# A change to a kernel

A Trainium2 kernel in raw Bass. Each change is traced through the code before it is run; then its result is given, and at the end why.

## The inputs

From the reference program:

~~~python
kernel_name = 'mk_adj_preln_d2_adj_r2_6b5831'
~~~

The reference program's inputs, by name, type and shape:

~~~text
x: float32 [128, 128, 256]
adj: int32 [128, 128, 128]
L0_gnn_W: float32 [256, 256]
L0_gnn_a: float32 [512, 1]
L1_gnn_attn_w: float32 [3, 512]
L1_gnn_attn_b: float32 [3]
L1_gnn_W1: float32 [3, 256, 1024]
L1_gnn_b1: float32 [3, 1024]
L1_gnn_W2: float32 [3, 1024, 256]
L1_gnn_b2: float32 [3, 256]
L1_gnn_g1: float32 [3, 256]
L1_gnn_beta1: float32 [3, 256]
L1_gnn_g2: float32 [3, 256]
L1_gnn_beta2: float32 [3, 256]
~~~

## The kernel

This version passes the check below. Parts that the changes do not touch are left out, as marked.

~~~python
from contextlib import ExitStack
import concourse.bass as bass
from concourse import mybir
F32 = mybir.dt.float32
F32R = mybir.dt.float32r
BF16 = mybir.dt.bfloat16
I32 = mybir.dt.int32
ALU = mybir.AluOpType
ACT = mybir.ActivationFunctionType
P = 128
D = 256
G = 4
B = 128
NG = B // G
L = 3
HID = 4 * D
MC = HID // P
DC = D // P
TOPK_ROUNDS = 2
EPS = 1e-5
SLOPE = 0.2
OFF = -2.0 ** 100
RISE = 4.0
FIRST_STEADY, LAST_STEADY = 5, NG - 6
class At:
    def __init__(self, i, a, b):
        self.i, self.a, self.b = i, a, b
    def __mod__(self, c):
        assert c == 2 and self.a % 2 == 0
        return self.b % 2
    def __add__(self, c):
        return At(self.i, self.a, self.b + c)
    def __sub__(self, c):
        return self + (-c)
    def __mul__(self, c):
        return At(self.i, self.a * c, self.b * c)
    def value(self):
        return self.i * self.a + self.b
def peeled(i, n):
    return isinstance(i, int) and i == n
def value(n):
    return n.value() if isinstance(n, At) else n
def here(k):
    return isinstance(k, At) or 0 <= k < NG
UNITS = sorted(((k, l) for k in range(NG) for l in range(L)), key=lambda u: L * u[0] + (L + 1) * u[1])
def seq(k, l):
    if isinstance(k, At):
        return k * L + ((L + 1) * l - L)
    return UNITS.index((k, l))
def earlier(k, l):
    return 0 if peeled(k, 0) else seq(k - 1, l) + 1
def before_last(k, l):
    return seq(k, l) - 1 if isinstance(k, At) else max(seq(k, l) - 1, 0)
def ht_at(k, l):
    return k % 2 if isinstance(k, At) else (seq(k, l) + 1) % 2
def a_at(k, l, m):
    return ((L + 1) * l * MC + m) % 3 if isinstance(k, At) else (seq(k, l) * MC + m) % 3
def ready(k, l):
    return k + 1 if l == 0 else k * 2 + 2
def chunks_before(k, l, m):
    c = seq(k, l) * MC + m
    return c - 2 if isinstance(k, At) else max(c - 2, 0)
def some(n):
    return isinstance(n, At) or n > 0
def settle(eng, held, n):
    if isinstance(n, At):
        eng.sem_inc(held, 1)
def build_program(nc, x, adj, W0, a0, attn_w, attn_b, W1, b1, W2, b2, g1, be1, g2, be2, out):
    ctx = ExitStack()
    with ctx:
        def sb(name, shape, dt=F32):
            return ctx.enter_context(nc.sbuf_tensor(name, [P] + shape, dt))
        def bank(name):
            return ctx.enter_context(nc.psum_tensor(name, [P, 512], F32))
        def sem(name):
            return ctx.enter_context(nc.semaphore(name))
        def flat(ap):
            return ap.rearrange("p a n -> p (a n)")
        w1_hi = sb("w1_hi", [L, DC, HID], F32R)
        w1_lo = sb("w1_lo", [L, DC, HID], F32R)
        w2_hi = sb("w2_hi", [L, MC, D], F32R)
        w2_lo = sb("w2_lo", [L, MC, D], F32R)
# ... lines 83 to 95 left out
        ident = sb("ident", [P])
        minus_half, minus_one, eps_col = (sb(n, [G]) for n in ("minus_half", "minus_one", "eps_col"))
        X = sb("X", [L, G, D])
        H = sb("H", [L, G, D])
        ht_hi = sb("ht_hi", [2, DC, G * P], F32R)
        ht_lo = sb("ht_lo", [2, DC, G * P], F32R)
        A = sb("A", [3, G * P])
# ... lines 103 to 105 left out
        U = sb("U", [G, P])
# ... lines 107 to 121 left out
        def stats_of(name):
            return dict(six=sb(name + "_six", [G, 6]), mv=sb(name + "_mv", [G, 2]), ve=sb(name + "_ve", [G]),
                        nm=sb(name + "_nm", [G]), rstd=sb(name + "_rstd", [G]), nmr=sb(name + "_nmr", [G]))
# ... lines 125 to 127 left out
        nmax, den, rden = (sb("a_" + n, [G]) for n in ("nmax", "den", "rden"))
        e0 = sb("e0", [2, G])
        znmax, zden, zrden = (sb("z_" + n, [G]) for n in ("nmax", "den", "rden"))
        top = sb("top", [TOPK_ROUNDS, G, 8])
        w0_stage = el[:]
        w1_stage = X[:, 1:3].rearrange("p l g d -> p (l g d)").rearrange("p (c n) -> p c n", c=DC)
        w2_stage = H[:, 1:3].rearrange("p l g d -> p (l g d)").rearrange("p (c n) -> p c n", c=MC)
        b2_row = A[:].rearrange("p a n -> p (a n)")[:, 0:L * D]
        a0_row = U[:].rearrange("p g m -> p (g m)").rearrange("p (j d) -> p j d", j=2)
        ps_mm = [bank("ps_mm0"), bank("ps_mm1")]
        ps_ff = [bank("ps_ff0"), bank("ps_ff1")]
        ps_s, ps_ag, ps_ht, ps_0 = bank("ps_s"), bank("ps_ag"), bank("ps_ht"), bank("ps_0")
        mask_park = nc.dram_tensor("mask_park", [NG, P, G * P], BF16, kind="Internal").ap()
        s = {}
        for name in (
            "cols_in", "rows_in", "wij_in", "w0_in", "w0_hi_made", "w0_split", "a0_in", "wa_summed", "wa_turned", "wa_made", "w1_hi_made", "bb_made", "w1_biased", "b1_made", "w1_split", "w2_hi_made", "w2_split",
            "const_made", "ident_zero", "hold_vector", "hold_sync", "hold_pool",
            "adj_in", "mask_parked", "mask_made", "adj_sum", "x1_out", "out_added",
            "xst_six", "xst_mv", "xst_ve", "xst_rstd", "xst_nmr", "x_norm",
            "e0_made", "e0_turned", "z_leaky", "z_masked", "z_maxed", "z_exped",
            "z_rden_made", "z_top1", "z_rest", "z_top2", "z_kept", "z_turned", "pt0_made", "z_mixed", "mix_hi_made", "mix_split", "z_agg",
            "z_out_made", "elu_exped", "elu_plus", "elu_minus", "x1_made",
            "rst_six", "rst_mv", "rst_ve", "rst_rstd", "rst_nmr",
            "sij_made", "sib_made", "sj_turned", "scores_leaky", "masked", "maxed", "exped", "rden_made", "p_turned", "pt_made",
            "agg_made", "y1_made",
# ... lines 153 to 168 left out
        LOW_ON_VECTOR = [1, 3, 5, 7]
        LOW_ON_GPSIMD = [m for m in range(MC) if m not in LOW_ON_VECTOR]
        def row(ap, n):
            return ap.rearrange("(o n) -> o n", o=1).to_broadcast([P, n])
        def schedule(opening, iteration, closing, eng):
            opening()
            for i in range(FIRST_STEADY, LAST_STEADY + 1):
                iteration(i)
            closing()
        block = ctx.enter_context(nc.Block())
        @block.sync
        def _(sp):
            def load_w1(l):
                if l:
                    sp.wait_ge(s["w1_split"], l)
                sp.dma_start(w1_stage, W1[l].rearrange("(c p) n -> p c n", p=P)).then_inc(s_w1[l], 16)
            def load_w2(l):
                if l:
                    sp.wait_ge(s["w2_split"], l)
                sp.dma_start(w2_stage, W2[l].rearrange("(c p) n -> p c n", p=P)).then_inc(s_w2[l], 16)
            def load_a0():
                sp.dma_start(a0_row, row(a0.rearrange("n o -> (n o)"), 2 * D).rearrange("p (j d) -> p j d", j=2)).then_inc(s["a0_in"], 16)
            def load_w0():
                sp.dma_start(w0_stage, W0.rearrange("(c p) n -> p c n", p=P)).then_inc(s["w0_in"], 16)
            def load_wij():
                sp.dma_start(wij_row[:].rearrange("p a b c -> p (a b c)"), row(attn_w.rearrange("l n -> (l n)"), L * 2 * D)).then_inc(s["wij_in"], 16)
                sp.dma_start(b_att[:], row(attn_b, L)).then_inc(s["wij_in"], 16)
            def load_rows():
                for dst, src in ((flat(g1_row[:]), g1), (flat(bb_row[:]), be1), (b2_row, b2), (flat(g2_row[:]), g2), (flat(be2_row[:]), be2)):
                    sp.dma_start(dst, row(src.rearrange("l n -> (l n)"), L * D)).then_inc(s["rows_in"], 16)
            def load_cols():
                with nc.allow_non_contiguous_dma(reason="three short columns, once"):
                    sp.dma_start(g1_col[:], g1.rearrange("l (c p) -> p l c", p=P)).then_inc(s["cols_in"], 16)
                    sp.dma_start(be1_col[:], be1.rearrange("l (c p) -> p l c", p=P)).then_inc(s["cols_in"], 16)
                    sp.dma_start(b1_col[:], b1.rearrange("l (c p) -> p l c", p=P)).then_inc(s["cols_in"], 16)
            def load_x(k):
                if not here(k):
                    return
                if not (peeled(k, 0) or peeled(k, 1)):
                    sp.wait_ge(s["elu_plus"], value(k * 2 - 2))
                    settle(sp, s["hold_sync"], k * 2 - 2)
                sp.dma_start(xr[:, k % 2], x_g[value(k)]).then_inc(s_xin[k % 2], 16)
            def load_adj(k):
                if not here(k):
                    return
                if not peeled(k, 0):
                    sp.wait_ge(s["mask_made"], value(k * 2))
                    settle(sp, s["hold_sync"], k * 2)
                sp.dma_start(adj_sb[:], adj_g[value(k)]).then_inc(s["adj_in"], 16)
            def park_mask(k):
                if not here(k):
                    return
                sp.wait_ge(s["mask_made"], value(k * 2 + 2))
                settle(sp, s["hold_sync"], k * 2 + 2)
                sp.dma_start(mask_park[value(k)], mask_out[:].rearrange("p g m -> p (g m)")).then_inc(s["mask_parked"], 16)
            def store_x1(k):
                if not here(k):
                    return
                sp.wait_ge(s["x1_made"], value(k * 2 + 2))
                settle(sp, s["hold_sync"], k * 2 + 2)
                sp.dma_start(out_g[value(k)], x1[:]).then_inc(s["x1_out"], 16)
            def load_mask(k, l):
                if not here(k):
                    return
                sp.wait_ge(s["mask_parked"], value(k * 16 + 16))
                settle(sp, s["hold_sync"], k * 16 + 16)
                if not peeled(k, 0):
                    sp.wait_ge(s["masked"], value(seq(k - 1, l) + 1))
                    settle(sp, s["hold_sync"], seq(k - 1, l) + 1)
                sp.dma_start(mask_in[:, l].rearrange("p g m -> p (g m)"), mask_park[value(k)]).then_inc(s_mask[l], 16)
            def opening():
                load_x(0)
                load_adj(0)
                load_w0()
                load_a0()
                load_w1(0)
                load_w2(0)
                load_wij()
                load_cols()
                load_x(1)
                load_rows()
                load_w1(1)
                load_adj(1)
                park_mask(0)
                load_mask(0, 0)
                park_mask(1)
                load_w1(2)
                load_w2(1)
                load_mask(0, 1)
                load_x(2)
                store_x1(0)
                load_adj(2)
                load_w2(2)
                store_x1(1)
                load_mask(1, 0)
                load_x(3)
                park_mask(2)
                load_adj(3)
                load_mask(2, 0)
                load_mask(1, 1)
                park_mask(3)
                load_adj(4)
                load_mask(0, 2)
                store_x1(2)
                load_x(4)
                load_mask(2, 1)
                park_mask(4)
                load_adj(5)
                load_x(5)
                load_mask(3, 0)
                park_mask(5)
                store_x1(3)
                load_mask(1, 2)
                store_x1(4)
                load_adj(6)
                load_mask(4, 0)
                load_adj(7)
                load_mask(3, 1)
                load_mask(5, 0)
                load_x(6)
                load_mask(4, 1)
                load_mask(2, 2)
                load_mask(3, 2)
                park_mask(6)
                store_x1(5)
                load_x(7)
                load_x(8)
            def iteration(i):
                load_mask(i + 1, 0)
                load_adj(i + 3)
                load_mask(i, 1)
                load_mask(i - 1, 2)
                park_mask(i + 2)
                store_x1(i + 1)
                load_x(i + 4)
# ... lines 304 to 333 left out
        def _(pool):
            pool.memset(ident[:], 0.0).then_inc(s["ident_zero"], 1)
            pool.wait_ge(s["ident_zero"], 1)
            pool.affine_select(out=ident[:], in_=ident[:], compare_op=ALU.not_equal, fill=1.0, base=0,
                               pattern=[[-1, P]], channel_multiplier=1).then_inc(s["const_made"], 1)
            pool.memset(minus_half[:], -0.5).then_inc(s["const_made"], 1)
            pool.memset(minus_one[:], -1.0).then_inc(s["const_made"], 1)
# ... lines 341 to 352 left out
            def x_coefs(k):
                if not here(k):
                    return
                if peeled(k, 0):
                    pool.wait_ge(s["const_made"], 4)
                coefs("x", k, s["x_norm"])
            def r_coefs(k):
                if not here(k):
                    return
                coefs("r", k, s_x[0])
            def h_coefs(k, l):
                if not here(k):
                    return
                coefs("h", seq(k, l), s["h_norm"])
            def y_coefs(k, l):
                if not here(k):
                    return
                coefs("y", seq(k, l), s["y_norm"])
# ... lines 371 to 385 left out
            def h_bias(k, l, half):
                if not here(k):
                    return
                two = slice(2 * half, 2 * half + 2)
                if peeled(k, 0) and l == 0:
                    pool.wait_ge(s["bb_made"], 1)
                pool.wait_ge(s_scaled[l], value(k * 2 + half + 1))
                pool.tensor_tensor(H[:, l, two], H[:, l, two], bb_row[:, l:l + 1, :].to_broadcast([P, 2, D]),
                                   ALU.add).then_inc(s_res[l], 1)
            def a_low(k, l, m):
                if not here(k):
                    return
                at, free = a_at(k, l, m), chunks_before(k, l, m)
                pool.wait_ge(s["a_hi_made"], value(seq(k, l) * MC + m + 1))
                if some(free):
                    pool.wait_ge(s["mm2_made"], value(free))
                pool.tensor_tensor(a_lo[:, at], A[:, at], a_hi[:, at].bitcast(F32), ALU.subtract).then_inc(s["a_lo_gpsimd"], 1)
            def y_scale(k, l, half):
                if not here(k):
                    return
                two = slice(2 * half, 2 * half + 2)
                pool.wait_ge(s["y_norm"], value(seq(k, l) + 1))
                pool.tensor_tensor(H[:, l, two], H[:, l, two], g2_row[:, l:l + 1, :].to_broadcast([P, 2, D]),
                                   ALU.mult).then_inc(s_yscaled[l], 1)
# ... lines 410 to 424 left out
            def add_out(k):
                if not here(k):
                    return
                pool.wait_ge(s["y_final"], value(k * 2 + 2))
                settle(pool, s["hold_pool"], k)
                pool.wait_ge(s["x1_out"], value(k * 16 + 16))
                settle(pool, s["hold_pool"], k)
                pool.dma_start(out_g[value(k)], H[:, L - 1], accum_op=ALU.add).then_inc(s["out_added"], 16)
# ... lines 433 to 932 left out
        def _(act):
            def w1_high(l):
                act.wait_ge(s_w1[l], 16)
                if l == 0:
                    act.wait_ge(s["cols_in"], 16 * 3)
                for d in range(DC):
                    last = act.activation(w1_hi[:, l, d], w1_stage[:, d], ACT.Identity, scale=g1_col[:, l, d:d + 1])
                last.then_inc(s["w1_hi_made"], 1)
            def w2_high(l):
                act.wait_ge(s_w2[l], 16)
                act.activation(w2_hi[:, l], w2_stage, ACT.Copy).then_inc(s["w2_hi_made"], 1)
            def gelu(k, l, m):
                if not here(k):
                    return
                c, free = seq(k, l) * MC + m, chunks_before(k, l, m)
                if peeled(k, 0) and m == 0:
                    act.wait_ge(s["b1_made"], l + 1)
                    act.wait_ge(s["bb_made"], 1)
                act.wait_ge(s["mm1_made"], value(c + 1))
                if some(free):
                    act.wait_ge(s["mm2_made"], value(free))
                act.activation(A[:, a_at(k, l, m)], ps_mm[m % 2][:], ACT.Gelu,
                               bias=b1_col[:, l, m:m + 1]).then_inc(s["gelu_made"], 1)
            def a_high(k, l, m):
                if not here(k):
                    return
                c, at = seq(k, l) * MC + m, a_at(k, l, m)
                act.wait_ge(s["gelu_made"], value(c + 1))
                act.activation(a_hi[:, at], A[:, at], ACT.Copy).then_inc(s["a_hi_made"], 1)
            def norm(name, n, dst, src, func, done):
                st = stats[name]
                act.wait_ge(s[name + "st_nmr"], value(n + 1))
                for g in range(G):
                    last = act.activation(dst(g), src(g), func, bias=st["nmr"][:, g:g + 1], scale=st["rstd"][:, g:g + 1])
                last.then_inc(done, 1)
            def y_norm(k, l):
                if not here(k):
                    return
                norm("y", seq(k, l), lambda g: H[:, l, g], lambda g: H[:, l, g], ACT.Identity, s["y_norm"])
            def h_norm(k, l):
                if not here(k):
                    return
                norm("h", seq(k, l), lambda g: X[:, l, g], lambda g: X[:, l, g], ACT.Identity, s["h_norm"])
            def r_norm(k):
                if not here(k):
                    return
                if not peeled(k, 0):
                    act.wait_ge(s["h_turned"], value(earlier(k, 0) * 2))
                    act.wait_ge(s_scaled[0], value(k * 2))
                norm("r", k, lambda g: X[:, 0, g], lambda g: x1[:, g], ACT.Relu, s_x[0])
            def x0_norm(k):
                if not here(k):
                    return
                if some(k):
                    act.wait_ge(s["z_mixed"], value(k * 2))
                norm("x", k, lambda g: hn0[:, g], lambda g: xr[:, k % 2, g], ACT.Relu, s["x_norm"])
# ... lines 989 to 1009 left out
            def p_copy(k, l):
                if not here(k):
                    return
                n = seq(k, l)
                act.wait_ge(s["p_turned"], value(n + 1))
                if some(n):
                    act.wait_ge(s["agg_made"], value(n * 2))
                act.activation(pt[:], ps_s[:], ACT.Copy).then_inc(s["pt_made"], 1)
            def ht_high(k, l, d):
                if not here(k):
                    return
                act.wait_ge(s["h_turned"], value(seq(k, l) * 2 + d + 1))
                if some(before_last(k, l)):
                    act.wait_ge(s["mm1_made"], value(before_last(k, l) * MC))
                act.activation(ht_hi[:, ht_at(k, l), d], ps_ht[:], ACT.Copy).then_inc(s["ht_hi_made"], 1)
            def w0_high():
                act.wait_ge(s["w0_in"], 16)
                act.activation(w0_hi[:], w0_stage, ACT.Copy).then_inc(s["w0_hi_made"], 1)
            def wa_copy():
                act.wait_ge(s["wa_turned"], 1)
                act.activation(wa_row[:, 0], ps_0[:, 0:D], ACT.Copy, scale=RISE)
                act.activation(wa_row[:, 1], ps_0[:, D:2 * D], ACT.Copy).then_inc(s["wa_made"], 1)
            def mix_high(k, half):
                if not here(k):
                    return
                n = k * 2 + half
                act.wait_ge(s["z_mixed"], value(n + 1))
                if some(n):
                    act.wait_ge(s["z_agg"], value(n))
                act.activation(flat(mix_hi[:]), ps_0[:], ACT.Copy).then_inc(s["mix_hi_made"], 1)
            def z_leaky(k):
                if not here(k):
                    return
                act.wait_ge(s["e0_turned"], value(k + 1))
                if some(k):
                    act.wait_ge(s["z_turned"], value(k))
                for g in range(G):
                    last = act.activation(U0[:, g], ps_0[:, g * P:(g + 1) * P], ACT.Relu, bias=e0[:, 0, g:g + 1], scale=RISE)
                last.then_inc(s["z_leaky"], 1)
            def z_exps(k):
                if not here(k):
                    return
                act.wait_ge(s["z_maxed"], value(k + 1))
                if some(k):
                    act.wait_ge(s["z_rden_made"], value(k))
                for g in range(G):
                    last = act.activation(U0[:, g], U0[:, g], ACT.Exp, bias=znmax[:, g:g + 1], scale=-1.0, accum_out=zden[:, g:g + 1])
                last.then_inc(s["z_exped"], 1)
            def z_copy(k):
                if not here(k):
                    return
                act.wait_ge(s["z_turned"], value(k + 1))
                if some(k):
                    act.wait_ge(s["z_mixed"], value(k * 2))
                act.activation(pt0, ps_0[:], ACT.Copy).then_inc(s["pt0_made"], 1)
            def elu_exp(k, half):
                if not here(k):
                    return
                n, two = k * 2 + half, slice(2 * half, 2 * half + 2)
                act.wait_ge(s["z_out_made"], value(n + 1))
                if some(n):
                    act.wait_ge(s["x1_made"], value(n))
                act.activation(flat(el[:]), flat(x1[:, two]), ACT.Exp).then_inc(s["elu_exped"], 1)
            def opening():
                x0_norm(0)
                wa_copy()
                z_leaky(0)
                w0_high()
                z_exps(0)
                w1_high(0)
                z_copy(0)
                w2_high(0)
                mix_high(0, 0)
                elu_exp(0, 0)
                mix_high(0, 1)
                x0_norm(1)
                elu_exp(0, 1)
                z_leaky(1)
                w1_high(1)
                r_norm(0)
                z_exps(1)
                leaky(0, 0)
                exps(0, 0)
                p_copy(0, 0)
                z_copy(1)
                mix_high(1, 0)
                w2_high(1)
                h_norm(0, 0)
                ht_high(0, 0, 0)
                mix_high(1, 1)
                elu_exp(1, 0)
                ht_high(0, 0, 1)
                x0_norm(2)
                gelu(0, 0, 0)
                a_high(0, 0, 0)
                gelu(0, 0, 1)
                a_high(0, 0, 1)
                gelu(0, 0, 2)
                a_high(0, 0, 2)
                elu_exp(1, 1)
                w1_high(2)
                gelu(0, 0, 3)
                gelu(0, 0, 4)
                a_high(0, 0, 3)
                a_high(0, 0, 4)
                w2_high(2)
                gelu(0, 0, 5)
                a_high(0, 0, 5)
                gelu(0, 0, 6)
                a_high(0, 0, 6)
                gelu(0, 0, 7)
                a_high(0, 0, 7)
                r_norm(1)
                z_leaky(2)
                leaky(1, 0)
                exps(1, 0)
# ... lines 1126 to 1943 left out
        def _(dve):
            stt, tt, ts = dve.scalar_tensor_tensor, dve.tensor_tensor, dve.tensor_scalar
            def w1_low(l):
                dve.wait_ge(s["w1_hi_made"], l + 1)
                dve.wait_ge(s["w1_biased"], l + 1)
                for d in range(DC):
                    last = stt(out=w1_lo[:, l, d], in0=w1_stage[:, d], scalar=g1_col[:, l, d:d + 1],
                               in1=w1_hi[:, l, d].bitcast(F32), op0=ALU.mult, op1=ALU.subtract)
                last.then_inc(s["w1_split"], 1)
            def w2_low(l):
                dve.wait_ge(s["w2_hi_made"], l + 1)
                tt(w2_lo[:, l], w2_stage, w2_hi[:, l].bitcast(F32), ALU.subtract).then_inc(s["w2_split"], 1)
            def bias_rows():
                dve.wait_ge(s["rows_in"], 16 * 5)
                tt(flat(bb_row[:]), flat(bb_row[:]), b2_row, ALU.add).then_inc(s["bb_made"], 1)
            def bias_cols(l):
                dve.wait_ge(s["w1_biased"], l + 1)
                tt(b1_col[:, l], b1_col[:, l], ps_ff[1 - l % 2][:, l * MC:(l + 1) * MC], ALU.add).then_inc(s["b1_made"], 1)
            def moments(name, n, src):
                st, short = stats[name], name + "st_"
                if some(n):
# ... lines 1965 to 1974 left out
            def x_moments(k):
                if not here(k):
                    return
                dve.wait_ge(s_xin[k % 2], value((k - k % 2) * 8 + 16))
                moments("x", k, lambda g: xr[:, k % 2, g])
            def r_moments(k):
                if not here(k):
                    return
                dve.wait_ge(s["x1_made"], value(k * 2 + 2))
                moments("r", k, lambda g: x1[:, g])
            def masks(k):
                if not here(k):
                    return
                dve.wait_ge(s["adj_in"], value(k * 16 + 16))
                if peeled(k, 0):
                    dve.wait_ge(s["const_made"], 4)
                else:
                    dve.wait_ge(s["z_masked"], value(k))
                    dve.wait_ge(s["mask_parked"], value(k * 16))
                ts(mask0[:], adj_sb[:], 0.0, OFF, ALU.is_le, ALU.mult).then_inc(s["mask_made"], 1)
                tt(adj_sb[:], adj_sb[:], ident[:].rearrange("p (o m) -> p o m", o=1).to_broadcast([P, G, P]),
                   ALU.add).then_inc(s["adj_sum"], 1)
                dve.wait_ge(s["adj_sum"], value(k + 1))
                ts(mask_out[:], adj_sb[:], 0.0, OFF, ALU.is_le, ALU.mult).then_inc(s["mask_made"], 1)
            def w0_low():
                dve.wait_ge(s["w0_hi_made"], 1)
                tt(w0_lo[:], w0_stage, w0_hi[:].bitcast(F32), ALU.subtract).then_inc(s["w0_split"], 1)
            def wa_sums():
                dve.wait_ge(s["w0_in"], 16)
                dve.wait_ge(s["a0_in"], 16)
                for j in range(2):
                    for c in range(DC):
                        last = dve.tensor_tensor_reduce(
                            out=junk0[j][:, c].bitcast(BF16), in0=w0_stage[:, c], in1=a0_row[:, j], scale=1.0, scalar=0.0,
                            op0=ALU.mult, op1=ALU.add, accum_out=wa_col[:, j, c:c + 1])
                last.then_inc(s["wa_summed"], 1)
            def e0_scores(k):
                if not here(k):
                    return
                if peeled(k, 0):
                    dve.wait_ge(s["wa_made"], 1)
                dve.wait_ge(s["x_norm"], value(k + 1))
                settle(dve, s["hold_vector"], k + 1)
                if some(k):
                    dve.wait_ge(s["z_leaky"], value(k))
                settle(dve, s["hold_vector"], k)
                for g in range(G):
                    for j in range(2):
                        last = dve.tensor_tensor_reduce(
                            out=junk0[j][:, g].bitcast(BF16), in0=hn0[:, g], in1=wa_row[:, j], scale=1.0, scalar=0.0,
                            op0=ALU.mult, op1=ALU.add, accum_out=e0[:, j, g:g + 1])
                last.then_inc(s["e0_made"], 1)
            def z_mask(k):
                if not here(k):
                    return
                dve.wait_ge(s["z_leaky"], value(k + 1))
                dve.wait_ge(s["mask_made"], value(k * 2 + 1))
                tt(flat(U0[:]), flat(U0[:]), flat(mask0[:]), ALU.add).then_inc(s["z_masked"], 1)
            def z_max(k):
                if not here(k):
                    return
                dve.wait_ge(s["z_masked"], value(k + 1))
                settle(dve, s["hold_vector"], k + 1)
                for g in range(G):
                    last = dve.tensor_tensor_reduce(out=U0[:, g], in0=ps_0[:, g * P:(g + 1) * P], in1=U0[:, g], scale=-SLOPE,
                                                    scalar=3e38, op0=ALU.add, op1=ALU.min, accum_out=znmax[:, g:g + 1])
                last.then_inc(s["z_maxed"], 1)
            def z_recip(k):
                if not here(k):
                    return
                dve.wait_ge(s["z_exped"], value(k + 1))
                dve.reciprocal(zrden[:], zden[:]).then_inc(s["z_rden_made"], 1)
# ... lines 2047 to 2071 left out
            def mix_low(k, half):
                if not here(k):
                    return
                dve.wait_ge(s["mix_hi_made"], value(k * 2 + half + 1))
                tt(flat(mix_lo[:]), ps_0[:], flat(mix_hi[:]).bitcast(F32), ALU.subtract).then_inc(s["mix_split"], 1)
            def z_out(k, half):
                if not here(k):
                    return
                n = k * 2 + half
                dve.wait_ge(s["z_rden_made"], value(k + 1))
                dve.wait_ge(s["z_agg"], value(n + 1))
                if some(k):
                    dve.wait_ge(s["x1_out"], value(k * 16))
                    dve.wait_ge(s_x[0], value(k))
                for g in range(2):
                    j = 2 * half + g
                    last = ts(x1[:, j], ps_0[:, g * D:(g + 1) * D], zrden[:, j:j + 1], None, ALU.mult)
                last.then_inc(s["z_out_made"], 1)
            def elu(k, half):
                if not here(k):
                    return
                n, two = k * 2 + half, slice(2 * half, 2 * half + 2)
                dve.wait_ge(s["elu_exped"], value(n + 1))
                stt(out=flat(x1[:, two]), in0=flat(x1[:, two]), scalar=0.0, in1=flat(xr[:, k % 2, two]),
                    op0=ALU.max, op1=ALU.add).then_inc(s["elu_plus"], 1)
                ts(flat(el[:]), flat(el[:]), 1.0, -1.0, ALU.min, ALU.add).then_inc(s["elu_minus"], 1)
                dve.wait_ge(s["elu_plus"], value(n + 1))
                dve.wait_ge(s["elu_minus"], value(n + 1))
                tt(flat(x1[:, two]), flat(x1[:, two]), flat(el[:]), ALU.add).then_inc(s["x1_made"], 1)
            def node_scores(k, l):
                if not here(k):
                    return
                n = seq(k, l)
                if peeled(k, 0) and l == 0:
                    dve.wait_ge(s["wij_in"], 16 * 2)
                dve.wait_ge(s_x[l], value(ready(k, l)))
                settle(dve, s["hold_vector"], ready(k, l))
# ... lines 2109 to 2116 left out
            def scores_mask(k, l):
                if not here(k):
                    return
                n = seq(k, l)
                dve.wait_ge(s["scores_leaky"], value(n + 1))
                dve.wait_ge(s_mask[l], value(k * 16 + 16))
                tt(flat(U[:]), flat(U[:]), flat(mask_in[:, l]), ALU.add).then_inc(s["masked"], 1)
            def scores_max(k, l):
                if not here(k):
# ... lines 2126 to 2133 left out
            def recip(k, l):
                if not here(k):
                    return
                n = seq(k, l)
                dve.wait_ge(s["exped"], value(n + 1))
                if some(n):
                    dve.wait_ge(s["y1_made"], value(n * 2))
                dve.reciprocal(rden[:], den[:]).then_inc(s["rden_made"], 1)
            def y1_sum(k, l, half):
# ... lines 2143 to 2147 left out
                for g in range(2):
                    j = 2 * half + g
                    last = stt(out=X[:, l, j], in0=ps_ag[:, g * D:(g + 1) * D], scalar=rden[:, j:j + 1], in1=X[:, l, j],
                               op0=ALU.mult, op1=ALU.add)
                last.then_inc(s["y1_made"], 1)
            def y1_moments(k, l):
                if not here(k):
                    return
                n = seq(k, l)
                dve.wait_ge(s["y1_made"], value(n * 2 + 2))
                moments("h", n, lambda g: X[:, l, g])
            def ht_low(k, l, d):
                if not here(k):
                    return
                n = seq(k, l) * 2 + d
                dve.wait_ge(s["ht_hi_made"], value(n + 1))
                tt(ht_lo[:, ht_at(k, l), d], ps_ht[:], ht_hi[:, ht_at(k, l), d].bitcast(F32), ALU.subtract).then_inc(s["ht_split"], 1)
            def a_low(k, l, m):
                if not here(k):
                    return
                at, free = a_at(k, l, m), chunks_before(k, l, m)
                dve.wait_ge(s["a_hi_made"], value(seq(k, l) * MC + m + 1))
                if some(free):
                    dve.wait_ge(s["mm2_made"], value(free))
                tt(a_lo[:, at], A[:, at], a_hi[:, at].bitcast(F32), ALU.subtract).then_inc(s["a_lo_vector"], 1)
            def y_sum(k, l):
                if not here(k):
# ... lines 2175 to 2182 left out
            def y_moments(k, l):
                if not here(k):
                    return
                n = seq(k, l)
                dve.wait_ge(s["y_made"], value(n + 1))
                moments("y", n, lambda g: H[:, l, g])
            def opening():
# ... lines 2190 to 2195 left out
                z_topk(0)
                w1_low(0)
                w0_low()
                bias_cols(0)
                z_recip(0)
                mix_low(0, 0)
                x_moments(1)
                bias_rows()
                z_out(0, 0)
                w2_low(0)
                mix_low(0, 1)
                masks(1)
                elu(0, 0)
                e0_scores(1)
                z_out(0, 1)
                elu(0, 1)
                r_moments(0)
                z_mask(1)
                z_max(1)
# ... lines 2215 to 2223 left out
                y1_moments(0, 0)
                mix_low(1, 0)
                z_recip(1)
                x_moments(2)
                z_out(1, 0)
                bias_cols(2)
                ht_low(0, 0, 0)
                mix_low(1, 1)
                ht_low(0, 0, 1)
                w2_low(1)
                elu(1, 0)
                z_out(1, 1)
                a_low(0, 0, 1)
                masks(2)
                elu(1, 1)
                w1_low(2)
                a_low(0, 0, 3)
                r_moments(1)
                w2_low(2)
                a_low(0, 0, 5)
                e0_scores(2)
                a_low(0, 0, 7)
                node_scores(1, 0)
                y_sum(0, 0)
                scores_mask(1, 0)
                scores_max(1, 0)
                z_mask(2)
                z_max(2)
# ... lines 2252 to 2854 left out
        def _(pe):
            pe.wait_ge(s["const_made"], 4)
            def mm1(k, l, m):
                if not here(k):
                    return
                c = seq(k, l) * MC + m
                if m == 0:
                    pe.wait_ge(s["ht_split"], value(seq(k, l) * 2 + 2))
                    if peeled(k, 0):
                        pe.wait_ge(s["w1_split"], l + 1)
                if some(c - 1):
                    pe.wait_ge(s["gelu_made"], value(c - 1))
                for d in range(DC):
                    cols = slice(m * P, (m + 1) * P)
                    pe.matmul(ps_mm[m % 2][:], w1_hi[:, l, d, cols], ht_hi[:, ht_at(k, l), d], start=(d == 0), stop=False)
                    pe.matmul(ps_mm[m % 2][:], w1_lo[:, l, d, cols], ht_hi[:, ht_at(k, l), d], start=False, stop=False)
                    last = pe.matmul(ps_mm[m % 2][:], w1_hi[:, l, d, cols], ht_lo[:, ht_at(k, l), d], start=False, stop=(d == DC - 1))
                last.then_inc(s["mm1_made"], 1)
            def mm2(k, l, m):
                if not here(k):
                    return
                n, at = seq(k, l), a_at(k, l, m)
                if m == 0:
                    if peeled(k, 0):
                        pe.wait_ge(s["w2_split"], l + 1)
                    if peeled(k, 0) and l == 0:
                        pe.wait_ge(s["b1_made"], L)
                    if some(n):
                        pe.wait_ge(s["y_made"], value(n))
                if m in LOW_ON_VECTOR:
                    pe.wait_ge(s["a_lo_vector"], value(n * len(LOW_ON_VECTOR) + LOW_ON_VECTOR.index(m) + 1))
                else:
                    pe.wait_ge(s["a_lo_gpsimd"], value(n * len(LOW_ON_GPSIMD) + LOW_ON_GPSIMD.index(m) + 1))
                for g in range(G):
                    out_g, cols = ps_ff[g // 2][:, g % 2 * D:(g % 2 + 1) * D], slice(g * P, (g + 1) * P)
                    first, final = m == 0 and g % 2 == 0, m == MC - 1 and g % 2 == 1
                    pe.matmul(out_g, a_hi[:, at, cols], w2_hi[:, l, m], start=first, stop=False, skip_group_check=True)
                    pe.matmul(out_g, a_hi[:, at, cols], w2_lo[:, l, m], start=False, stop=False, skip_group_check=True)
                    last = pe.matmul(out_g, a_lo[:, at, cols], w2_hi[:, l, m], start=False, stop=final, skip_group_check=True)
                last.then_inc(s["mm2_made"], 1)
            def turn_sj(k, l):
                if not here(k):
                    return
                n = seq(k, l)
                pe.wait_ge(s["sij_made"], value(n + 1))
                if some(n):
                    pe.wait_ge(s["pt_made"], value(n))
                for g in range(G):
                    last = pe.matmul(ps_s[:, g * P:(g + 1) * P], sij[:, l, 1, g:g + 1].to_broadcast([P, P]), ident[:], is_transpose=True,
                                     start=(g == 0), stop=(g == G - 1), skip_group_check=True)
                last.then_inc(s["sj_turned"], 1)
            def turn_p(k, l):
                if not here(k):
                    return
                n = seq(k, l)
                pe.wait_ge(s["exped"], value(n + 1))
                for g in range(G):
                    last = pe.transpose(ps_s[:, g * P:(g + 1) * P], U[:, g], ident[:])
                last.then_inc(s["p_turned"], 1)
            def agg(k, l, half):
                if not here(k):
                    return
                n = seq(k, l)
                pe.wait_ge(s["pt_made"], value(n + 1))
                if some(n * 2 + half):
                    pe.wait_ge(s["y1_made"], value(n * 2 + half))
                for g in range(2):
                    j = 2 * half + g
                    last = pe.matmul(ps_ag[:, g * D:(g + 1) * D], pt[:, j * P:(j + 1) * P], X[:, l, j],
                                     start=(g == 0), stop=(g == 1), skip_group_check=True)
                last.then_inc(s["agg_made"], 1)
            def turn_h(k, l, d):
                if not here(k):
                    return
                n = seq(k, l) * 2 + d
                pe.wait_ge(s["h_norm"], value(seq(k, l) + 1))
                if some(n):
                    pe.wait_ge(s["ht_split"], value(n))
                for g in range(G):
                    last = pe.transpose(ps_ht[:, g * P:(g + 1) * P], X[:, l, g, d * P:(d + 1) * P], ident[:])
                last.then_inc(s["h_turned"], 1)
            def w1_bias(l):
                pe.wait_ge(s_w1[l], 16)
                if l == 0:
                    pe.wait_ge(s["cols_in"], 16 * 3)
                if l > 1:
                    pe.wait_ge(s["b1_made"], l - 1)
                for m in range(MC):
                    for d in range(DC):
                        last = pe.matmul(ps_ff[1 - l % 2][:, l * MC + m:l * MC + m + 1], w1_stage[:, d, m * P:(m + 1) * P],
                                         be1_col[:, l, d:d + 1], start=(m == 0 and d == 0),
                                         stop=(m == MC - 1 and d == DC - 1), skip_group_check=True)
                last.then_inc(s["w1_biased"], 1)
            def turn_wa():
                pe.wait_ge(s["wa_summed"], 1)
                for j in range(2):
                    for c in range(DC):
                        last = pe.transpose(ps_0[:, j * D + c * P:j * D + (c + 1) * P], wa_col[:, j, c:c + 1].to_broadcast([P, P]), ident[:])
                last.then_inc(s["wa_turned"], 1)
            def turn_e0(k):
                if not here(k):
                    return
                pe.wait_ge(s["e0_made"], value(k + 1))
                if some(k):
                    pe.wait_ge(s["z_out_made"], value(k * 2))
                for g in range(G):
                    last = pe.matmul(ps_0[:, g * P:(g + 1) * P], e0[:, 1, g:g + 1].to_broadcast([P, P]), ident[:], is_transpose=True,
                                     start=(g == 0), stop=(g == G - 1), skip_group_check=True)
                last.then_inc(s["e0_turned"], 1)
            def turn_z(k):
                if not here(k):
                    return
                pe.wait_ge(s["z_kept"], value(k + 1))
                for g in range(G):
                    last = pe.transpose(ps_0[:, g * P:(g + 1) * P], U0[:, g], ident[:])
                last.then_inc(s["z_turned"], 1)
            def z_mix(k, half):
                if not here(k):
                    return
                n = k * 2 + half
                pe.wait_ge(s["pt0_made"], value(k + 1))
                if some(n):
                    pe.wait_ge(s["z_out_made"], value(n))
                for c in range(DC):
                    for g in range(2):
                        j = 2 * half + g
                        last = pe.matmul(ps_0[:, (2 * c + g) * P:(2 * c + g + 1) * P], hn0[:, j, c * P:(c + 1) * P], pt0[:, j * P:(j + 1) * P],
                                         start=(c == 0 and g == 0), stop=(c == DC - 1 and g == 1), skip_group_check=True)
                last.then_inc(s["z_mixed"], 1)
            def z_agg(k, half):
                if not here(k):
                    return
                if peeled(k, 0) and half == 0:
                    pe.wait_ge(s["w0_split"], 1)
                pe.wait_ge(s["mix_split"], value(k * 2 + half + 1))
                for g in range(2):
                    out_g, rows = ps_0[:, g * D:(g + 1) * D], slice(g * P, (g + 1) * P)
                    for c in range(DC):
                        pe.matmul(out_g, mix_hi[:, c, rows], w0_hi[:, c], start=(g == 0 and c == 0), stop=False, skip_group_check=True)
                        pe.matmul(out_g, mix_hi[:, c, rows], w0_lo[:, c], start=False, stop=False, skip_group_check=True)
                        last = pe.matmul(out_g, mix_lo[:, c, rows], w0_hi[:, c], start=False, stop=(g == 1 and c == DC - 1),
                                         skip_group_check=True)
                last.then_inc(s["z_agg"], 1)
            def opening():
                turn_wa()
                turn_e0(0)
                w1_bias(0)
                turn_z(0)
                z_mix(0, 0)
                z_agg(0, 0)
                z_mix(0, 1)
                z_agg(0, 1)
                turn_e0(1)
                w1_bias(1)
                turn_sj(0, 0)
                turn_p(0, 0)
                agg(0, 0, 0)
                turn_z(1)
                agg(0, 0, 1)
                z_mix(1, 0)
                w1_bias(2)
                z_agg(1, 0)
                turn_h(0, 0, 0)
                z_mix(1, 1)
                turn_h(0, 0, 1)
                z_agg(1, 1)
                mm1(0, 0, 0)
                mm1(0, 0, 1)
                mm1(0, 0, 2)
                mm1(0, 0, 3)
                mm2(0, 0, 0)
                mm2(0, 0, 1)
                mm1(0, 0, 4)
                mm2(0, 0, 2)
                mm1(0, 0, 5)
                mm1(0, 0, 6)
                mm2(0, 0, 3)
                mm1(0, 0, 7)
                mm2(0, 0, 4)
                mm2(0, 0, 5)
                mm2(0, 0, 6)
                mm2(0, 0, 7)
                turn_e0(2)
                turn_sj(1, 0)
                turn_p(1, 0)
                agg(1, 0, 0)
# ... lines 3041 to 3797 left out
_INS = ["x", "adj", "L0_gnn_W", "L0_gnn_a", "L1_gnn_attn_w", "L1_gnn_attn_b", "L1_gnn_W1", "L1_gnn_b1",
        "L1_gnn_W2", "L1_gnn_b2", "L1_gnn_g1", "L1_gnn_beta1", "L1_gnn_g2", "L1_gnn_beta2"]
def kernel(**inputs):
# ... lines 3801 to 3806 left out
    for name in _INS:
        a = np.ascontiguousarray(inputs[name])
        arrays["in_" + name] = a
        args.append(nc.dram_tensor("in_" + name, a.shape, mb.dt.from_np(a.dtype), kind="ExternalInput").ap())
    args.append(nc.dram_tensor("out_0", (B, P, D), F32, kind="ExternalOutput").ap())
# ... lines 3812 to 3815 left out
~~~

## The check

Each version is built for the chip and then run in the instruction-level simulator with its race detector on. The run must end, and the outputs must be finite and agree with the reference within bounds. A version can fail by a data race, a semaphore race, a deadlock, NaN or inf, wrong values, a read of memory that it has not written, or a refusal by the build. The simulator fills memory that was never written with NaN and refuses most reads of bytes that still belong to an earlier tile.

## Change 1, to the kernel above

~~~diff
--- before.py
+++ after.py
@@ -134,13 +134,17 @@
         w2_stage = H[:, 1:3].rearrange("p l g d -> p (l g d)").rearrange("p (c n) -> p c n", c=MC)
         b2_row = A[:].rearrange("p a n -> p (a n)")[:, 0:L * D]
         a0_row = U[:].rearrange("p g m -> p (g m)").rearrange("p (j d) -> p j d", j=2)
+        neg_ident = ht_hi[:, 0, 0, 0:P]
+        w2_flat = [w2_stage.rearrange("p c n -> p (c n)"), [flat(w2_hi[:, l]) for l in range(L)], [flat(w2_lo[:, l]) for l in range(L)]]
         ps_mm = [bank("ps_mm0"), bank("ps_mm1")]
         ps_ff = [bank("ps_ff0"), bank("ps_ff1")]
         ps_s, ps_ag, ps_ht, ps_0 = bank("ps_s"), bank("ps_ag"), bank("ps_ht"), bank("ps_0")
+        def w2_bank(l, q):
+            return (ps_ag, ps_ht)[q % 2] if l == 0 else (ps_s, ps_ag)[q % 2]
         mask_park = nc.dram_tensor("mask_park", [NG, P, G * P], BF16, kind="Internal").ap()
         s = {}
         for name in (
-            "cols_in", "rows_in", "wij_in", "w0_in", "w0_hi_made", "w0_split", "a0_in", "wa_summed", "wa_turned", "wa_made", "w1_hi_made", "bb_made", "w1_biased", "b1_made", "w1_split", "w2_hi_made", "w2_split",
+            "cols_in", "rows_in", "wij_in", "w0_in", "w0_hi_made", "w0_split", "a0_in", "wa_summed", "wa_turned", "wa_made", "w1_hi_made", "bb_made", "w1_biased", "b1_made", "neg_made", "w2_diffed", "w1_split", "w2_hi_made", "w2_split",
             "const_made", "ident_zero", "hold_vector", "hold_sync", "hold_pool",
             "adj_in", "mask_parked", "mask_made", "adj_sum", "x1_out", "out_added",
             "xst_six", "xst_mv", "xst_ve", "xst_rstd", "xst_nmr", "x_norm",
@@ -184,7 +188,7 @@
                 sp.dma_start(w1_stage, W1[l].rearrange("(c p) n -> p c n", p=P)).then_inc(s_w1[l], 16)
             def load_w2(l):
                 if l:
-                    sp.wait_ge(s["w2_split"], l)
+                    sp.wait_ge(s["w2_split"], 4 * l)
                 sp.dma_start(w2_stage, W2[l].rearrange("(c p) n -> p c n", p=P)).then_inc(s_w2[l], 16)
             def load_a0():
                 sp.dma_start(a0_row, row(a0.rearrange("n o -> (n o)"), 2 * D).rearrange("p (j d) -> p j d", j=2)).then_inc(s["a0_in"], 16)
@@ -1019,6 +1023,8 @@
                 if not here(k):
                     return
                 act.wait_ge(s["h_turned"], value(seq(k, l) * 2 + d + 1))
+                if peeled(k, 1) and l == 0:
+                    act.wait_ge(s["w2_diffed"], 4 * L)
                 if some(before_last(k, l)):
                     act.wait_ge(s["mm1_made"], value(before_last(k, l) * MC))
                 act.activation(ht_hi[:, ht_at(k, l), d], ps_ht[:], ACT.Copy).then_inc(s["ht_hi_made"], 1)
@@ -1070,9 +1076,16 @@
                 if some(n):
                     act.wait_ge(s["x1_made"], value(n))
                 act.activation(flat(el[:]), flat(x1[:, two]), ACT.Exp).then_inc(s["elu_exped"], 1)
+            def neg_ident_copy():
+                act.wait_ge(s["const_made"], 4)
+                act.activation(neg_ident, ident[:], ACT.Copy, scale=-1.0).then_inc(s["neg_made"], 1)
+            def w2_low(l, q):
+                act.wait_ge(s["w2_diffed"], 4 * l + q + 1)
+                act.activation(w2_flat[2][l][:, q * 512:(q + 1) * 512], w2_bank(l, q)[:], ACT.Copy).then_inc(s["w2_split"], 1)
             def opening():
                 x0_norm(0)
                 wa_copy()
+                neg_ident_copy()
                 z_leaky(0)
                 w0_high()
                 z_exps(0)
@@ -1080,6 +1093,10 @@
                 z_copy(0)
                 w2_high(0)
                 mix_high(0, 0)
+                w2_low(0, 0)
+                w2_low(0, 1)
+                w2_low(0, 2)
+                w2_low(0, 3)
                 elu_exp(0, 0)
                 mix_high(0, 1)
                 x0_norm(1)
@@ -1094,6 +1111,10 @@
                 z_copy(1)
                 mix_high(1, 0)
                 w2_high(1)
+                w2_low(1, 0)
+                w2_low(1, 1)
+                w2_low(1, 2)
+                w2_low(1, 3)
                 h_norm(0, 0)
                 ht_high(0, 0, 0)
                 mix_high(1, 1)
@@ -1113,6 +1134,10 @@
                 a_high(0, 0, 3)
                 a_high(0, 0, 4)
                 w2_high(2)
+                w2_low(2, 0)
+                w2_low(2, 1)
+                w2_low(2, 2)
+                w2_low(2, 3)
                 gelu(0, 0, 5)
                 a_high(0, 0, 5)
                 gelu(0, 0, 6)
@@ -1950,9 +1975,6 @@
                     last = stt(out=w1_lo[:, l, d], in0=w1_stage[:, d], scalar=g1_col[:, l, d:d + 1],
                                in1=w1_hi[:, l, d].bitcast(F32), op0=ALU.mult, op1=ALU.subtract)
                 last.then_inc(s["w1_split"], 1)
-            def w2_low(l):
-                dve.wait_ge(s["w2_hi_made"], l + 1)
-                tt(w2_lo[:, l], w2_stage, w2_hi[:, l].bitcast(F32), ALU.subtract).then_inc(s["w2_split"], 1)
             def bias_rows():
                 dve.wait_ge(s["rows_in"], 16 * 5)
                 tt(flat(bb_row[:]), flat(bb_row[:]), b2_row, ALU.add).then_inc(s["bb_made"], 1)
@@ -2202,7 +2224,6 @@
                 x_moments(1)
                 bias_rows()
                 z_out(0, 0)
-                w2_low(0)
                 mix_low(0, 1)
                 masks(1)
                 elu(0, 0)
@@ -2230,7 +2251,6 @@
                 ht_low(0, 0, 0)
                 mix_low(1, 1)
                 ht_low(0, 0, 1)
-                w2_low(1)
                 elu(1, 0)
                 z_out(1, 1)
                 a_low(0, 0, 1)
@@ -2239,7 +2259,6 @@
                 w1_low(2)
                 a_low(0, 0, 3)
                 r_moments(1)
-                w2_low(2)
                 a_low(0, 0, 5)
                 e0_scores(2)
                 a_low(0, 0, 7)
@@ -2876,7 +2895,7 @@
                 n, at = seq(k, l), a_at(k, l, m)
                 if m == 0:
                     if peeled(k, 0):
-                        pe.wait_ge(s["w2_split"], l + 1)
+                        pe.wait_ge(s["w2_split"], 4 * l + 4)
                     if peeled(k, 0) and l == 0:
                         pe.wait_ge(s["b1_made"], L)
                     if some(n):
@@ -2896,6 +2915,8 @@
                 if not here(k):
                     return
                 n = seq(k, l)
+                if peeled(k, 1) and l == 0:
+                    pe.wait_ge(s["w2_split"], 4 * L)
                 pe.wait_ge(s["sij_made"], value(n + 1))
                 if some(n):
                     pe.wait_ge(s["pt_made"], value(n))
@@ -2915,6 +2936,8 @@
                 if not here(k):
                     return
                 n = seq(k, l)
+                if peeled(k, 0) and l == 0 and half == 0:
+                    pe.wait_ge(s["w2_split"], 4)
                 pe.wait_ge(s["pt_made"], value(n + 1))
                 if some(n * 2 + half):
                     pe.wait_ge(s["y1_made"], value(n * 2 + half))
@@ -2995,12 +3018,30 @@
                         last = pe.matmul(out_g, mix_lo[:, c, rows], w0_hi[:, c], start=False, stop=(g == 1 and c == DC - 1),
                                          skip_group_check=True)
                 last.then_inc(s["z_agg"], 1)
+            def w2_diff(l, q):
+                c, cols = 4 * l + q, slice(q * 512, (q + 1) * 512)
+                pe.wait_ge(s["w2_hi_made"], l + 1)
+                if c == 0:
+                    pe.wait_ge(s["neg_made"], 1)
+                if c > 1:
+                    pe.wait_ge(s["w2_split"], c - 1)
+                if c == 4:
+                    pe.wait_ge(s["pt_made"], 1)
+                if c == 5:
+                    pe.wait_ge(s["y1_made"], 2)
+                pe.matmul(w2_bank(l, q)[:], ident[:], w2_flat[0][:, cols], start=True, stop=False)
+                last = pe.matmul(w2_bank(l, q)[:], neg_ident, w2_flat[1][l][:, cols], start=False, stop=True)
+                last.then_inc(s["w2_diffed"], 1)
             def opening():
                 turn_wa()
                 turn_e0(0)
                 w1_bias(0)
                 turn_z(0)
                 z_mix(0, 0)
+                w2_diff(0, 0)
+                w2_diff(0, 1)
+                w2_diff(0, 2)
+                w2_diff(0, 3)
                 z_agg(0, 0)
                 z_mix(0, 1)
                 z_agg(0, 1)
@@ -3011,6 +3052,10 @@
                 agg(0, 0, 0)
                 turn_z(1)
                 agg(0, 0, 1)
+                w2_diff(1, 0)
+                w2_diff(1, 1)
+                w2_diff(1, 2)
+                w2_diff(1, 3)
                 z_mix(1, 0)
                 w1_bias(2)
                 z_agg(1, 0)
@@ -3028,6 +3073,10 @@
                 mm2(0, 0, 2)
                 mm1(0, 0, 5)
                 mm1(0, 0, 6)
+                w2_diff(2, 0)
+                w2_diff(2, 1)
+                w2_diff(2, 2)
+                w2_diff(2, 3)
                 mm2(0, 0, 3)
                 mm1(0, 0, 7)
                 mm2(0, 0, 4)
~~~

### Trace

1. Hunks, in diff order.
- New views: `neg_ident` over `ht_hi[:, 0, 0, 0:P]`; `w2_flat` over `w2_stage`, `w2_hi` and `w2_lo`. `w2_bank` gives ps_ag/ps_ht for l=0 and ps_s/ps_ag otherwise.
- Semaphores `neg_made` and `w2_diffed` are added.
- `load_w2` waits for w2_split 4*l instead of l.
- `ht_high` for (1,0) waits for w2_diffed 12.
- ScalarE gets `neg_ident_copy` and `w2_low(l, q)`, four calls after `mix_high(0, 0)`, four after `w2_high(1)`, four after `w2_high(2)`.
- VectorE loses `w2_low` and its three calls.
- `mm2` waits for w2_split 4*l+4; `turn_sj(1, 0)` waits for 12; `agg(0, 0, 0)` waits for 4.
- TensorE gets `w2_diff(l, q)`: four calls after `z_mix(0, 0)`, four after `agg(0, 0, 1)`, four after `mm1(0, 0, 6)`.

2. Operands. `w2_stage` is H[:, 1:3], 2*4*256 = 2048 columns; `w2_hi[:, l]` is 8*256 = 2048. Slices q*512 to (q+1)*512 for q = 0..3 cover exactly 2048. Each output is 512 fp32, one 2 KiB bank, which the Trainium skill's PSUM page states as the limit of one matmul. The first matmul pairs fp32 with fp32, the second F32R with F32R. ScalarE may read PSUM, and it writes SBUF here. `ident` times the stage minus w2_hi gives the residue, so the arithmetic is the intended one.

3. Is `neg_ident` written before it is read, and kept until the last read? `neg_ident_copy` waits for const_made 4 and increments neg_made; c = 0 waits for neg_made 1. Unit (0,0) has seq 0, so ht_at = (0+1)%2 = 1 and slot 0 is untouched. Unit (1,0) sorts at 3 against 4 for (0,1), so its seq is 1 and its slot is 0. Its `ht_high` carries `act.wait_ge(s["w2_diffed"], 4 * L)`, 12 increments, after the last read. Closed.

4. Banks for l=0. c = 0 and 2 use ps_ag, c = 1 and 3 use ps_ht. `pe.wait_ge(s["w2_split"], c - 1)` gives 1 for c=2 and 2 for c=3, so the ScalarE copy of the same bank is over. The next user of ps_ag is `agg(0, 0, 0)`, waiting for 4. `turn_h(0, 0, 0)` on ps_ht comes later on the TensorE queue than that wait. Closed by the wait in `agg`.

5. Banks for l=1 and 2. c=4 writes ps_s and waits for pt_made 1, after `p_copy(0, 0)` has read it. c=5 writes ps_ag and waits for y1_made 2, after both halves of unit (0,0) were consumed. c=8 waits for w2_split 7 and so follows the copy of c=6; c=9 waits for 8. `turn_sj(1, 0)` waits for 12 before ps_s is used again, and `agg(1, 0, 0)` follows it on the queue. No bank conflict is found.

6. Stage reuse. `load_w2(1)` waits for w2_split 4, the fourth ScalarE copy, which follows the fourth diff and so the stage reads. `load_w2(2)` waits for 8. For layer 2, the TensorE page states that matmuls complete in program order, so the end of `mm2(0, 0, 7)` follows w2_diff(2, 3). The later H[:, 1:3] writers are in omitted lines (h_scale, partly y_sum), so nothing more is claimed there.

7. Can the l=0 group advance? TensorE: `z_mix(0, 0)` raises z_mixed to 1, then w2_diff(0, 0) waits for w2_hi_made 1. ScalarE: `w2_high(0)` stands before `mix_high(0, 0)` and waits only for the load. Then mix_high waits for z_mixed 1, already made. c=2 waits for w2_split 1, from `w2_low(0, 0)`, which needs w2_diffed 1 from c=0. The chain turns. Closed for l=0.

8. Can the l=1 group advance the same way? TensorE order is:
~~~
agg(0, 0, 1)
w2_diff(1, 0) ... w2_diff(1, 3)
z_mix(1, 0)
~~~
ScalarE order is:
~~~
z_copy(1)
mix_high(1, 0)
w2_high(1)
w2_low(1, 0)
~~~
`w2_diff(1, 0)` begins with `pe.wait_ge(s["w2_hi_made"], l + 1)`, value 2. The only printed increment is in `w2_high`: `w2_high(0)` makes 1, `w2_high(1)` makes 2. So TensorE stops until `w2_high(1)` runs.

9. What stands before `w2_high(1)`? `mix_high(1, 0)` has n = 1*2+0 = 2 and waits `act.wait_ge(s["z_mixed"], value(n + 1))`, value 3. z_mixed is raised by `z_mix(0, 0)`, `z_mix(0, 1)` and third by `z_mix(1, 0)`. That third call is behind the four w2_diff(1, q) on TensorE. Both waits sit in the in-order instruction stream of their engine, so ScalarE cannot reach `w2_high(1)` and TensorE cannot reach `z_mix(1, 0)`.

10. Could another supplier break the cycle? The value 2 of w2_hi_made and the value 3 of z_mixed each come from one call. In l=0 the order was the reverse: z_mix ahead of the diffs and `w2_high` ahead of mix_high. For l=1 both are turned round. TensorE holds at w2_hi_made 1, ScalarE at z_mixed 2. VectorE then holds at `mix_low(1, 0)`, waiting for mix_hi_made 3. The cycle holds on every schedule.

11. The l=2 group, briefly. ScalarE's `w2_high(2)` comes after `a_high(0, 0, 4)`, which needs mm1 up to chunk 4; TensorE has issued mm1 up to 6 before the diffs. mm1 5 and 6 wait for gelu_made 4 and 5, and gelu 3 and 4 are before `w2_high(2)`. This group alone would advance, but it is not reached.

12. Weighing. Operands, the neg_ident slot, banks and counts close by printed lines. The circular wait between `w2_diff(1, 0)` and `mix_high(1, 0)` is certain and comes early in the opening, with no race or bad read found before it. The forecast is that the run never ends: ScalarE and TensorE wait on each other.

Verdict before the run: it deadlocks (chance of passing: 2 in 100).

### Result

The version deadlocked.

~~~text
DeadlockException: Deadlock detected!
simulate(): machine quiescent with 7 timeline(s) still parked — deadlock:
  Core 0: ACT waits for PE, PE waits for ACT.
  Core 0: ACT is stuck at I-5986 (EventSemaphore, just before kernel.py:1045): z_mixed (Sem149) is 2 and must be >= 3. PE I-24349 (Matmult, kernel.py:3004) would add 1, but comes 16 instructions after I-24328, where PE is stuck; 61 more instructions would add to it.
  Core 0: PE is stuck at I-24328 (EventSemaphore, just before kernel.py:3032): w2_hi_made (Sem117) is 1 and must be >= 2. ACT I-5989 (Activation, kernel.py:947) would add 1, but comes 2 instructions after I-5986, where ACT is stuck; 1 more instruction would add to it.
  Core 0: DVE is stuck at I-14336 (TensorTensor, kernel.py:2098): mix_hi_made (Sem150) is 2 and must be >= 3. ACT I-5987 (Activation, kernel.py:1045) would add 1, but comes 1 instruction after I-5986, where ACT is stuck; 61 more instructions would add to it.
  Core 0: SP is stuck at I-92 (DMACopy, kernel.py:192): w2_split (Sem118) is 4 and must be >= 8. ACT I-5991 (Activation, kernel.py:1084) would add 1, but comes 3 instructions after I-5986, where ACT is stuck; 7 more instructions would add to it.
  Core 0: PL is stuck at I-655 (EventSemaphore, just before kernel.py:351): xst_mv (Sem131) is 2 and must be >= 3. DVE I-14349 (BNStatsAggregate, kernel.py:1995) would add 1, but comes 10 instructions after I-14336, where DVE is stuck; 29 more instructions would add to it.
~~~

## Trying a fix

Steps 8 to 10 found this: PE parks before w2_diff(1, 0) with w2_hi_made 1 of 2, while ACT parks at mix_high(1, 0) with z_mixed 2 of 3. Issuing z_mix(1, 0) before the four diffs restores the l=0 order; no matching slip appears in the l=2 group.

~~~diff
--- before.py
+++ after.py
@@ -3053,9 +3053,9 @@
                 turn_z(1)
                 agg(0, 0, 1)
+                z_mix(1, 0)
                 w2_diff(1, 0)
                 w2_diff(1, 1)
                 w2_diff(1, 2)
                 w2_diff(1, 3)
-                z_mix(1, 0)
                 w1_bias(2)
                 z_agg(1, 0)
~~~

z_mix(1, 0) waits only for pt0_made 2 and z_out_made 2, both raised ahead of the stop, so z_mixed reaches 3 and ACT passes to w2_high(1). The message puts SP already at load_w2(2), so the second load was issued. The diffs use ps_s and ps_ag, not ps_0, so the move adds no bank conflict. The remaining risk is a fault in left-out lines, chiefly the later writers of H[:, 1:3], though turn_sj(1, 0) waits for w2_split 12 before layer 1 can proceed. Chance of passing: 87 in 100.

The patched version passed the check.

The run confirms that the cycle is gone and that the l=2 group completes in the simulator; the patched version was not run on a chip. The patch cures the fault and keeps the whole change. "restores the l=0 order" holds on TensorE alone: ScalarE still issues `mix_high(1, 0)` ahead of `w2_high(1)`. `z_agg(1, 0)` still queues behind the diffs. Moving `w2_high(1)` alone ahead of `mix_high(1, 0)`, in place of the patch, would not mend the order. `w2_diff(1, 2)` has c = 6 and waits for w2_split 5, which `w2_low(1, 0)` supplies, and that call would still stand behind `mix_high(1, 0)`. `w2_diff(1, 3)` waits for 6 in the same way, so `w2_low(1, 0)` and `w2_low(1, 1)` would have to move ahead too.

## Why change 1 failed

The rule is that an in-order queue cannot pass an unmet wait; the message shows it where it says that the supplier "comes 16 instructions after". The same ScalarE order stands in the passing kernel. It was safe there because no TensorE wait on w2_hi_made preceded `z_mix(1, 0)`.

A chip would likely hang too (not run): the Trainium skill's page on hangs names an unsatisfiable set of semaphore waits as a cause, and its TensorE page lets only LDWEIGHTS move ahead.

The trace in hindsight. The forecast was right, and by the true cause; steps 8 to 10 decided it.

Step 6 is false in "The later H[:, 1:3] writers are in omitted lines": `h_bias`, `y_norm` and `y_scale` are printed and also write H[:, l]. Its doubt over `h_scale` and `y_sum` rested on left-out lines, and the finding did not depend on it.

Step 11's forecast that the l=2 group would advance was not reached in the failing run. The patched version leaves that group alone and passed, which settles it for the simulator.

To carry over. When work moves to another engine's in-order queue behind a new wait, find the instruction that supplies the awaited count and check what stands ahead of it on its own queue, once per repeated group, since here l=0 had the safe order and l=1 the reversed one.
